# A change to a kernel

A Trainium2 kernel in raw Bass. Each change is traced through the code before it is run; then its result is given, and at the end why.

## The inputs

From the reference program:

~~~python
kernel_name = 'mk_perceiver_d2_seqx_r8_4eccc6'
~~~

The reference program's inputs, by name, type and shape:

~~~text
x: float32 [8, 32, 256]
ctx_2048: float32 [8, 512, 256]
mask_BxS2_bk0: bool [8, 512]
L0_attn_norm_w: float32 [256]
L0_attn_norm_b: float32 [256]
L0_attn_x_proj_w: float32 [256, 256]
L0_attn_dt_proj_w: float32 [256, 128]
L0_attn_dt_proj_b: float32 [256]
L0_attn_A_log: float32 [256, 64]
L0_attn_D_param: float32 [256]
L0_attn_out_proj_w: float32 [256, 256]
L0_ffn_gate_w: float32 [256, 64]
L0_ffn_bias: float32 [64]
L0_ffn_w_gate: float32 [64, 256, 96]
L0_ffn_w_up: float32 [64, 256, 96]
L0_ffn_w_down: float32 [64, 96, 256]
L0_ffn_ws_gate: float32 [256, 96]
L0_ffn_ws_up: float32 [256, 96]
L0_ffn_ws_down: float32 [96, 256]
L1_xattn_Wq: float32 [256, 256]
L1_xattn_bq: float32 [256]
L1_xattn_Wkv: float32 [256, 512]
L1_xattn_bkv: float32 [512]
L1_xattn_Wp: float32 [256, 256]
L1_xattn_bp: float32 [256]
L1_attn_W_in: float32 [1024, 256]
L1_attn_conv_w: float32 [512, 1, 4]
L1_attn_conv_b: float32 [512]
L1_attn_W_out: float32 [256, 512]
L1_attn_W_mlp1: float32 [1024, 256]
L1_attn_W_mlp2: float32 [256, 1024]
L1_ffn_gate_weight: float32 [16, 256]
L1_ffn_w_gate: float32 [16, 256, 176]
L1_ffn_w_up: float32 [16, 256, 176]
L1_ffn_w_down: float32 [16, 176, 256]
L1_ffn_ws_gate: float32 [256, 352]
L1_ffn_ws_up: float32 [256, 352]
L1_ffn_ws_down: float32 [352, 256]
~~~

## The kernel

This version passes the check below. Parts that the changes do not touch are left out, as marked.

~~~python
import concourse.bass as bass
from concourse import mybir
from contextlib import ExitStack
F32 = mybir.dt.float32
BF16 = mybir.dt.bfloat16
F16 = mybir.dt.float16
I32 = mybir.dt.int32
ALU = mybir.AluOpType
ACT = mybir.ActivationFunctionType
AX = mybir.AxisListType
ds = bass.ds
P = 128
B, L, D = 8, 32, 256
T = B * L
TC = T // P
KC = D // P
S = 512
# ... lines 18 to 22 left out
N = 64
# ... lines 24 to 37 left out
H, HD = 16, 16
# ... lines 39 to 41 left out
class Steps:
    def __init__(self, eng, sem):
        self.eng, self.sem, self.n = eng, sem, 0
    def __call__(self, ins):
        self.n += 1
        ins.then_inc(self.sem, 1)
        self.eng.wait_ge(self.sem, self.n)
class LayerNorm:
# ... lines 50 to 58 left out
    def vector(self, dve, step, out, in_, done=None, each=None):
# ... lines 60 to 66 left out
        nc.vector.tensor_scalar(self.ve[:, :], self.mv[:, :, 1], LN_EPS, None, ALU.add).then_inc(self.var_ready, 1)
# ... lines 68 to 81 left out
        else:
            last.then_inc(done, 1)
# ... lines 84 to 92 left out
def keep_warm(nc, g, bank, count, width=4):
    moving = g["onesb"][:, :].unsqueeze(1).to_broadcast([P, width, P])
    for _ in range(count):
        nc.tensor.matmul(bank[:, 0:width * P].rearrange("p (a b) -> p a b", a=width), g["identb"][:, :], moving,
                         start=True, stop=True)
# ... lines 98 to 103 left out
    def sem(name):
        return ctx.enter_context(nc.semaphore(name))
# ... lines 106 to 108 left out
    g["ident"] = sb("ident", [P, P])
# ... lines 110 to 112 left out
    g["before"] = sb("before_bf16", [P, P], BF16)
    g["zeros"] = sb("zeros", [P, P])
# ... lines 115 to 121 left out
def xattn0_stage(nc, d, g):
    ctx, sb, banks, sem = scope(nc)
    x, ident, identb = g["x"], g["ident"], g["identb"]
    with ctx:
# ... lines 126 to 139 left out
        ps = banks("a_psum")
        ln = LayerNorm(nc, sb, sem, "a_ln")
        chain = sem("a_dve_chain")
# ... lines 143 to 157 left out
        with nc.Block() as block:
# ... lines 159 to 172 left out
            def _(pool):
# ... lines 174 to 181 left out
                nc.gpsimd.affine_select(out=g["before"][:, :], in_=g["before"][:, :], compare_op=ALU.is_gt, fill=0.0,
                                        base=0, pattern=[[1, P]], channel_multiplier=-1).then_inc(consts, 1)
                pool.wait_ge(consts, 9)
            @block.vector
            def _(dve):
# ... lines 187 to 191 left out
                step(nc.vector.tensor_scalar(negm[:, :, :], mask[:, :, :], NEG, -NEG, ALU.mult, ALU.add))
                step(nc.vector.tensor_reduce(valid[:, :], mask[:, :, :], AX.X, ALU.max))
                for t in range(TC):
# ... lines 195 to 197 left out
                    step(nc.vector.tensor_tensor(sc[:, t, :], sc[:, t, :], negm[:, t, :], ALU.add))
                    nc.vector.tensor_reduce(nmax[:, t:t + 1], sc[:, t, :], AX.X, ALU.max,
                                            negate=True).then_inc(max_ready, 1)
                for t in range(TC):
                    dve.wait_ge(exp_ready, t + 1)
                    step(nc.vector.reciprocal(rden[:, t:t + 1], den[:, t:t + 1]))
                    step(nc.vector.tensor_tensor(rden[:, t:t + 1], rden[:, t:t + 1], valid[:, t:t + 1], ALU.mult))
                    dve.wait_ge(read_ready, t + 1)
                    step(nc.vector.scalar_tensor_tensor(x[:, t, :], ps[:, 6 + t, 0:D], rden[:, t:t + 1], x[:, t, :],
                                                        ALU.mult, ALU.add))
            @block.scalar
            def _(act):
                ln.scalar(act)
                act.wait_ge(xnT_psum, 1)
                nc.scalar.activation(xnT[:, :, :], ps[:, 7, :].rearrange("p (k t) -> p k t", k=KC),
                                     ACT.Copy).then_inc(xnT_ready, 1)
# ... lines 214 to 217 left out
                for t in range(TC):
                    act.wait_ge(expT_psum, t + 1)
                    nc.scalar.activation(exT[:, t, :, :], ps[:, 2 + t, :].rearrange("p (c q) -> p c q", q=P),
                                         ACT.Copy).then_inc(expT_ready, 1)
            @block.tensor
            def _(pe):
                pe.wait_ge(consts, 9)
                pe.wait_ge(xn_ready, 1)
                transpose_tokens(nc, ps[:, 7, :], xn, ident).then_inc(xnT_psum, 1)
# ... lines 227 to 235 left out
                for t in range(TC):
                    pe.wait_ge(exp_ready, t + 1)
                    for c in range(S // P):
                        last = nc.tensor.transpose(ps[:, 2 + t, c * P:(c + 1) * P], ex[:, t, c * P:(c + 1) * P],
                                                   ident[:, :])
# ... lines 241 to 247 left out
                            last = nc.tensor.matmul(ps[j * L:(j + 1) * L, 6 + t, 0:D], exT[:, t, c, j * L:(j + 1) * L],
                                                    ctxk[:, b * (S // P) + c, :], start=(c == 0), stop=(c == S // P - 1))
                    last.then_inc(read_ready, 1)
def scan_stage(nc, d, g):
    ctx, sb, banks, sem = scope(nc)
    x, ident = g["x"], g["ident"]
    DCH = D // P
# ... lines 255 to 261 stand in the diff
        outwT = sb("b_outwT", [P, KC, D])
        cols = sb("b_cols", [P, 4, DCH])
        A = sb("b_A", [P, DCH, N])
        z = sb("b_z", [P, TC, D])
        zn = sb("b_zn", [P, TC, D])
        znT = sb("b_znT", [P, KC, T])
        zDT = sb("b_zDT", [P, KC, T])
        drT = sb("b_drT", [P, T])
        dtT = sb("b_dtT", [P, DCH, T])
        dtxT = sb("b_dtxT", [P, DCH, T])
        dtx = sb("b_dtx", [P, TC, D])
        bc = sb("b_bc", [P, TC, 2 * N])
        cT = sb("b_cT", [N, T])
        bdiag = [sb(f"b_bdiag{t}", [P, N, P]) for t in range(TC)]
# ... lines 276 to 285 stand in the diff
        w_in = sem("b_w_in")
        zn_ready = sem("b_zn_ready")
        zT_psum = sem("b_zT_psum")
        znT_ready = sem("b_znT_ready")
        proj_psum = sem("b_proj_psum")
        drT_ready = sem("b_drT_ready")
        bc_ready = sem("b_bc_ready")
        dt_psum = sem("b_dt_psum")
        cT_psum = sem("b_cT_psum")
        cT_ready = sem("b_cT_ready")
        cT_stored = sem("b_cT_stored")
        cb_in = sem("b_cb_in")
        spe_ready = sem("b_spe_ready")
        spu_ready = sem("b_spu_ready")
        spl_ready = sem("b_spl_ready")
        dt_ready = sem("b_dt_ready")
# ... lines 302 to 308 stand in the diff
        dA_ready = sem("b_dA_ready")
# ... lines 310 to 316 stand in the diff
        yT_ready = sem("b_yT_ready")
        out_psum = sem("b_out_psum")
        spent_before = g["spent"]
# ... lines 320 to 340 stand in the diff
                for dst, name in ((xpT, "xprojT"), (dtwT, "dtwT"), (cols, "cols0"), (A, "A_log"), (outwT, "outwT")):
                    sp.dma_start(dst[:], d[name]).then_inc(w_in, 16)
                sp.wait_ge(cT_ready, 1)
                sp.dma_start(d["c_scratch"], cT[:, :]).then_inc(cT_stored, 16)
                sp.wait_ge(cT_stored, 16)
                src = d["c_scratch"].rearrange("(g n) t -> g (n t)", n=NT)
                for q in range(4):
                    part = slice(q * TILES // 4, (q + 1) * TILES // 4)
                    sp.dma_start(cb[:, part, :], src[part, :].partition_broadcast(P)).then_inc(cb_in, 16)
                    sp.wait_ge(cb_in, 16 * (q + 1))
            @block.gpsimd
            def _(pool):
                for spent in spent_before:
                    pool.sem_clear(spent)
                for s in range(2):
# ... lines 356 to 372 stand in the diff
                lnA.vector(dve, step, z, x)
                lnB.vector(dve, step, zn, z)
                nc.vector.tensor_copy(lnA.std[:, :], lnB.rstd[:, :]).then_inc(zn_ready, 1)
                dve.wait_ge(w_in, 80)
                dve.wait_ge(zT_psum, 1)
                for k in range(KC):
                    step(nc.vector.tensor_scalar(znT[:, k, :], ps[:, 0, k * T:(k + 1) * T], cols[:, 0, k:k + 1],
                                                 cols[:, 1, k:k + 1], ALU.mult, ALU.add))
                    step(nc.vector.tensor_scalar(zDT[:, k, :], ps[:, 1, k * T:(k + 1) * T], cols[:, 3, k:k + 1],
                                                 None, ALU.mult))
                nc.vector.tensor_copy(lnA.std[:, :], lnB.rstd[:, :]).then_inc(znT_ready, 1)
                dve.wait_ge(proj_psum, 1)
                nc.vector.tensor_copy(drT[:, :], ps[:, 2, 0:T]).then_inc(drT_ready, 1)
# ... lines 386 to 445 stand in the diff
                lnA.scalar(act)
                lnB.scalar(act)
                act.wait_ge(w_in, 80)
                astep(nc.scalar.activation(A[:, :, :], A[:, :, :], ACT.Exp))
                astep(nc.scalar.activation(A[:, :, :], A[:, :, :], ACT.Copy, scale=-1.0))
                act.wait_ge(dt_psum, 1)
                for k in range(DCH):
                    astep(nc.scalar.activation(sp_l[:, k, :], ps[:, 4, k * T:(k + 1) * T], ACT.Abs,
                                               bias=cols[:, 2, k:k + 1]))
# ... lines 455 to 477 stand in the diff
                pe.wait_ge(zn_ready, 1)
                transpose_tokens(nc, ps[:, 0, :], zn, ident)
                transpose_tokens(nc, ps[:, 1, :], z, ident).then_inc(zT_psum, 1)
                keep_warm(nc, g, ps[:, 7, :], 13)
                pe.wait_ge(znT_ready, 1)
                pe.wait_ge(w_in, 80)
                for k in range(KC):
                    nc.tensor.matmul(ps[:, 2, 0:T], xpT[:, k, 0:RANK], znT[:, k, :], start=(k == 0), stop=(k == KC - 1))
                for t in range(TC):
                    for k in range(KC):
                        last = nc.tensor.matmul(ps[:, 3, t * 2 * N:(t + 1) * 2 * N], znT[:, k, t * P:(t + 1) * P],
# ... lines 489 to 491 left out
                for k in range(DCH):
                    last = nc.tensor.matmul(ps[:, 4, k * T:(k + 1) * T], dtwT[:, k * P:(k + 1) * P], drT[:, :],
                                            start=True, stop=True)
                last.then_inc(dt_psum, 1)
                pe.wait_ge(bc_ready, 1)
                for t in range(TC):
# ... lines 498 to 556 stand in the diff
        self.shared, self.unroll = shared, unroll
    def parts(self, w, width):
        n = KC * width
        return (w[:, 0:n].rearrange("p (k f) -> p k f", k=KC), w[:, n:2 * n].rearrange("p (k f) -> p k f", k=KC),
                w[:, 2 * n:].rearrange("p (c m) -> p c m", m=D))
MOE1 = Moe("f", NG1, EPG1, W1, W1, 1)
def row_chunks(width):
    return [(c, min(P, width - c * P)) for c in range(-(-width // P))]
def route1_logits(nc, dve, step, r, sem_max):
    dve.wait_ge(r.logits_ready, 1)
    step(nc.vector.tensor_reduce(r.nmax[:, :], r.logits_psum, AX.X, ALU.max, negate=True))
    step(nc.vector.tensor_tensor(r.scores[:, :, :], r.logits_psum,
                                 r.nmax[:, :].unsqueeze(2).to_broadcast([P, TC, E1]), ALU.add))
    nc.vector.tensor_copy(r.logit[:, :, :], r.scores[:, :, :]).then_inc(sem_max, 1)
def route1(nc, dve, step, r, sem_exp, g):
    dve.wait_ge(sem_exp, 1)
    step(nc.vector.tensor_reduce(r.sum[:, :], r.scores[:, :, :], AX.X, ALU.add))
    step(nc.vector.reciprocal(r.sum[:, :], r.sum[:, :]))
    step(nc.vector.tensor_tensor(r.ext[:, :, 0:E1], r.scores[:, :, :],
                                 r.sum[:, :].unsqueeze(2).to_broadcast([P, TC, E1]), ALU.mult))
# ... lines 577 to 585 left out
PAIRS = GRP // 2
# ... lines 587 to 595 left out
def route0(nc, step, r, sem_sel, sem_w):
    step(nc.vector.tensor_tensor(r.ext[:, :, 0:E0], r.scores[:, :, :],
                                 r.bias[:, :].unsqueeze(1).to_broadcast([P, TC, E0]), ALU.add))
# ... lines 599 to 603 left out
    step(nc.vector.tensor_tensor(r.gext[:, :, 0:G0], r.m8[:, :, :, 0], r.m8[:, :, :, 1], ALU.add))
# ... lines 605 to 608 left out
    step(nc.vector.tensor_scalar(r.gneg[:, :, :], r.gmask[:, :, :], NEG, -NEG, ALU.mult, ALU.add))
    e4 = r.ext[:, :, 0:E0].rearrange("p t (q e) -> p t q e", q=G0)
    step(nc.vector.tensor_tensor(e4, e4, r.gmask[:, :, :].unsqueeze(3).to_broadcast([P, TC, G0, per]), ALU.mult))
    step(nc.vector.tensor_tensor(e4, e4, r.gneg[:, :, :].unsqueeze(3).to_broadcast([P, TC, G0, per]), ALU.add))
# ... lines 613 to 617 left out
    step(nc.vector.tensor_scalar(r.pos[:, :, :], r.sel[:, :, :], -FAR, FAR, ALU.mult, ALU.add))
# ... lines 619 to 624 left out
def moe0_stage(nc, d, g):
    ctx, sb, banks, sem = scope(nc)
    x, ident = g["x"], g["ident"]
    XT, GU, AT, ST, OUT, ACC = range(6)
    with ctx:
# ... lines 630 to 663 left out
        late = sb("w0_late", [P, 2, SLOT0])
        g["w0"] = g["w0"] + [late[:, s, :] for s in range(2)]
        ps = banks("c_psum")
# ... lines 667 to 671 left out
        out_psum = ps[:, OUT, :].rearrange("p (q c) -> p q c", q=PAIRS)
# ... lines 673 to 675 left out
        chain = sem("c_dve_chain")
# ... lines 677 to 710 left out
        with nc.Block() as block:
# ... lines 712 to 721 left out
            def _(pool):
                nc.gpsimd.memset(r.ext[:, :, E0:], NEG).then_inc(pads_ready, 1)
                nc.gpsimd.memset(r.gext[:, :, G0:], NEG).then_inc(pads_ready, 1)
                nc.gpsimd.iota(slot_i[:, :], [[1, CAP0]], base=0, channel_multiplier=0).then_inc(slots_ready, 1)
# ... lines 726 to 731 left out
                nc.gpsimd.tensor_tensor(xr[:, :, :], xn[:, :, :], xp[0][:, :, :], ALU.subtract).then_inc(rest_ready, 1)
                pool.wait_ge(part_ready, 2)
                pool.wait_ge(rest_ready, 1)
                nc.gpsimd.tensor_tensor(xp[2][:, :, :], xr[:, :, :], xp[1][:, :, :], ALU.subtract).then_inc(part_ready, 1)
# ... lines 736 to 746 left out
            def _(dve):
# ... lines 748 to 758 left out
                nc.vector.tensor_tensor(r.pos[:, :, :], r.pos[:, :, :], count_psum, ALU.add).then_inc(pos_ready, 1)
# ... lines 760 to 781 left out
                def keep_out(grp):
# ... lines 783 to 785 left out
                    nc.vector.tensor_copy(out[grp % 2][:, :, :], out_psum).then_inc(out_ready, 1)
# ... lines 787 to 800 left out
            def _(act):
                ln.scalar(act)
                act.wait_ge(xnT_done, 1)
                nc.scalar.activation(xnT[:, :, :], ps[:, OUT, :].rearrange("p (k t) -> p k t", k=KC),
                                     ACT.Copy).then_inc(xnT_ready, 1)
                act.wait_ge(xn_ready, 1)
                nc.scalar.activation(xp[0][:, :, :], xn[:, :, :], ACT.Copy).then_inc(part_ready, 1)
# ... lines 808 to 815 left out
                nc.scalar.activation(xp[1][:, :, :], xr[:, :, :], ACT.Copy).then_inc(part_ready, 1)
                act.wait_ge(shared_aT_done, 1)
                nc.scalar.activation(shared_aT[:, :, :], at_psum, ACT.Copy).then_inc(shared_aT_ready, 1)
                act.wait_ge(pads_ready, 6)
                def keep_gathered(grp):
# ... lines 821 to 823 left out
                    nc.scalar.activation(xT[grp % 2][:, :, 0:SLOTS], xt_psum, ACT.Copy).then_inc(xT_ready, 1)
# ... lines 825 to 829 left out
                def keep_aT(grp):
# ... lines 831 to 833 left out
                    nc.scalar.activation(aT[grp % 2][:, :, :], at_psum, ACT.Copy).then_inc(aT_ready, 1)
# ... lines 835 to 842 left out
            def _(pe):
                keep_warm(nc, g, ps[:, 7, :], 14)
                nc.tensor.matmul(ps[:, ACC, :].rearrange("p (a b) -> p a b", a=4), g["zeros"][:, :],
                                 g["zeros"][:, :].unsqueeze(1).to_broadcast([P, 4, P]), start=True, stop=False,
                                 skip_group_check=True)
                pe.wait_ge(xn_ready, 1)
                transpose_tokens(nc, ps[:, OUT, :], xn, ident).then_inc(xnT_done, 1)
# ... lines 850 to 860 left out
                for t in range(TC):
                    for u, part in ((0, gate_s), (1, up_s)):
                        at = t * GU0 + u * F0
# ... lines 864 to 878 left out
                    last = nc.tensor.matmul(count_psum[:, t, :], g["before"][:, :], r.selb[:, t, :], start=(t == 0), stop=True)
# ... lines 880 to 937 left out
                def add_back(grp):
                    pe.wait_ge(back_ready, grp + 1)
                    pe.wait_ge(out_ready, grp + 1)
                    for q in range(PAIRS):
                        for t in range(TC):
                            last = nc.tensor.matmul(acc[t], back[grp % 3][:, q, t * P:(t + 1) * P], out[grp % 2][:, q, :],
                                                    start=False, stop=(grp == NGRP - 1 and q == PAIRS - 1),
                                                    skip_group_check=True)
# ... lines 946 to 958 left out
def moe_stage(nc, d, g, moe):
    ctx, sb, banks, sem = scope(nc)
    x, ident = g["x"], g["ident"]
    nm = moe.name
    experts, top = E1, K1
    W, UN = moe.width, moe.unroll
    rc = row_chunks(W)
    rc_shared = row_chunks(moe.shared)
    with ctx:
# ... lines 968 to 986 left out
        ps = banks(nm + "_psum")
# ... lines 988 to 992 left out
        chain = sem(nm + "_dve_chain")
# ... lines 994 to 1020 left out
        with nc.Block() as block:
# ... lines 1022 to 1054 left out
            def _(act):
                ln.scalar(act)
                act.wait_ge(xnT_psum, 1)
                nc.scalar.activation(xnT[:, :, :], ps[:, 6, :].rearrange("p (k t) -> p k t", k=KC),
                                     ACT.Copy).then_inc(xnT_ready, 1)
# ... lines 1060 to 1089 left out
            def _(pe):
                keep_warm(nc, g, ps[:, 7, :], 17)
                pe.wait_ge(xn_ready, 1)
                transpose_tokens(nc, ps[:, 6, :], xn, ident).then_inc(xnT_psum, 1)
# ... lines 1094 to 1153 left out
def quantize_queries(nc, step, src, scaled, out, rest, s, rs, absmax, qs, done):
    f3, i3, q3, r3 = (a[:, :, :].rearrange("p t (h e) -> p (t h) e", e=HD) for a in (src, scaled, out, rest))
    axes = [P, TC * H, HD]
    step(nc.vector.tensor_reduce(absmax, f3, AX.X, ALU.max, apply_absolute_value=True))
# ... lines 1158 to 1173 left out
    nc.vector.tensor_copy(columns(2)[0], q3).then_inc(done, 1)
def kv_stage(nc, d, g):
    ctx, sb, banks, sem = scope(nc)
    x, ident, identb = g["x"], g["ident"], g["identb"]
    STEPS = NKC // KPS
    KEYS = KPS * P
    with ctx:
# ... lines 1181 to 1204 left out
        ps = banks("k_psum")
# ... lines 1206 to 1211 left out
        w_in = sem("k_w_in")
        bias_in = sem("k_bias_in")
        cT_in = [sem(f"k_ctxT_in{s}") for s in range(2)]
        chain = sem("k_dve_chain")
# ... lines 1216 to 1241 left out
        with nc.Block() as block:
            @block.sync
            def _(sp):
                sp.dma_start(bkv[:, :], d["bkv"]).then_inc(bias_in, 16)
                for dst, name in ((wq, "wq"), (bq, "bq"), (wkv, "wkv")):
                    sp.dma_start(dst[:], d[name]).then_inc(w_in, 16)
                for s in range(2):
                    sp.dma_start(cT[s][:, :, :], d["ctxT"][:, :, s * KEYS:(s + 1) * KEYS]).then_inc(cT_in[s], 16)
                def load(m, s, i, more):
                    if more:
# ... lines 1252 to 1255 left out
                        sp.dma_start(cT[s][:, :, :], d["ctxT"][:, :, ds(ahead, KEYS)]).then_inc(cT_in[s], 16)
                all_steps(sp, load)
            @block.vector
            def _(dve):
# ... lines 1260 to 1263 left out
                dve.wait_ge(w_in, 48)
# ... lines 1265 to 1275 left out
                def quantize_keys(m, s, i, more):
# ... lines 1277 to 1286 left out
                    nc.vector.tensor_tensor(i4, k4, rs4.unsqueeze(3).to_broadcast([P, KPS, H, HD]), ALU.mult).then_inc(k_read, 1)
# ... lines 1288 to 1290 left out
                    nc.vector.tensor_tensor(kq[s][:, :, :].rearrange("p c (h e) -> p (c h) e", e=HD), i3,
                                            sc[:, :].unsqueeze(2).to_broadcast([P, KPS * H, HD]), ALU.mult).then_inc(kq_ready, 1)
                    if isinstance(m, int) and m == STEPS - 1:
# ... lines 1294 to 1296 left out
                        nc.vector.tensor_tensor(rest[s][:, :, :], kq[s][:, :, :], parts[s][:, 0],
                                                ALU.subtract).then_inc(rest_ready, 1)
# ... lines 1299 to 1301 left out
                        nc.vector.tensor_tensor(parts[s][:, 2], rest[s][:, :, :], parts[s][:, 1],
                                                ALU.subtract).then_inc(part2_ready, 1)
# ... lines 1304 to 1313 left out
            def _(pool):
                nc.gpsimd.memset(bias_rows[:, :], 0.0).then_inc(bias_ready, 1)
                pool.wait_ge(bias_in, 16)
                for q in range(K_PARTS - 1):
                    pool.wait_ge(bias_ready, 2 + 2 * q)
                    nc.gpsimd.tensor_tensor(bias_rest[q][:, :], ([bkv] + bias_rest)[q][:, :], bias_part[q][:, :],
                                            ALU.subtract).then_inc(bias_ready, 1)
                pool.sem_inc(rest_ready, 2)
                def split(m, s, i, more):
# ... lines 1323 to 1325 left out
                    nc.gpsimd.tensor_tensor(rest[s][:, :, :], kq[s][:, :, :], parts[s][:, 0], ALU.subtract).then_inc(rest_ready, 1)
                    pool.wait_ge(part1_ready, m + 1)
                    nc.gpsimd.tensor_tensor(parts[s][:, 2], rest[s][:, :, :], parts[s][:, 1], ALU.subtract).then_inc(part2_ready, 1)
                all_steps(pool, split)
            @block.scalar
            def _(act):
# ... lines 1332 to 1334 left out
                nc.scalar.activation(bias_part[0][:, :], bkv[:, :], ACT.Copy).then_inc(bias_ready, 1)
                for q in range(1, K_PARTS):
                    act.wait_ge(bias_ready, 1 + 2 * q)
                    nc.scalar.activation(bias_part[q][:, :], bias_rest[q - 1][:, :], ACT.Copy).then_inc(bias_ready, 1)
                    if q == 1:
                        act.wait_ge(xnT_psum, 1)
                        nc.scalar.activation(xnT[:, :, :], ps[:, 4, :].rearrange("p (k t) -> p k t", k=KC),
                                             ACT.Copy).then_inc(xnT_ready, 1)
                act.wait_ge(bias_ready, 2 * K_PARTS)
                for q in range(K_PARTS):
                    row = slice(32 * q, 32 * q + 1)
                    nc.scalar.activation(bias_rows[row, :], bias_part[q][row, :], ACT.Copy).then_inc(bias_ready, 1)
# ... lines 1347 to 1349 left out
                def copy_values(m, s):
                    act.wait_ge(kv_psum, m + 1)
                    nc.scalar.activation(v[:, ds(m * KPS, KPS), :], psum_kv(s, 1), ACT.Copy).then_inc(v_read, 1)
                def copy_turned(m, s, i):
                    act.wait_ge(kT_psum, m + 3)
                    act.wait_ge(kT_stored[s], i * 16 + 16)
                    nc.scalar.activation(kT[s][:, :, :], psT[s], ACT.Copy).then_inc(kT_ready, 1)
                def store(m, s):
                    act.wait_ge(kT_ready, m + 3)
                    act.dma_start(g["kT_store"][:, :, ds(m * KEYS, KEYS)], kT[s][:, :, :]).then_inc(kT_stored[s], 16)
                def split(m, s, i, more):
                    act.wait_ge(kq_ready, m + 1)
                    act.wait_ge(kT_psum, m + 1)
                    nc.scalar.activation(parts[s][:, 0], kq[s][:, :, :], ACT.Copy).then_inc(part0_ready, 1)
# ... lines 1364 to 1370 left out
                    nc.scalar.activation(parts[s][:, 1], rest[s][:, :, :], ACT.Copy).then_inc(part1_ready, 1)
# ... lines 1372 to 1380 left out
            def _(pe):
# ... lines 1382 to 1384 left out
                transpose_tokens(nc, ps[:, 4, :], xn, ident).then_inc(xnT_psum, 1)
                pe.wait_ge(xnT_ready, 1)
                pe.wait_ge(w_in, 48)
# ... lines 1388 to 1392 left out
                def project(m, s, i):
                    pe.wait_ge(cT_in[s], i * 16 + 16)
                    pe.wait_ge(k_read, m + 1)
                    pe.wait_ge(v_read, m + 1)
                    for part in range(2):
                        cols = slice(part * D, (part + 1) * D)
                        for j in range(KPS):
                            for k in range(KC):
                                nc.tensor.matmul(psum_kv(s, part)[:, j, :], cT[s][:, k, j * P:(j + 1) * P], wkv[:, k, cols],
                                                 start=(k == 0), stop=False)
                            last = nc.tensor.matmul(psum_kv(s, part)[:, j, :], g["onesb"][0:K_PARTS * 32, :],
                                                    bias_rows[:, cols], start=False, stop=True)
                    last.then_inc(kv_psum, 1)
# ... lines 1406 to 1425 left out
def xattn1_stage(nc, d, g):
    ctx, sb, banks, sem = scope(nc)
    x, ident, identb = g["x"], g["ident"], g["identb"]
    QT = 4
    QUARTER = NK // QT
# ... lines 1431 to 1438 left out
    RING = tuple(j for j in BY_PE if j < 2) + ("values",) + tuple(j for j in BY_PE if j >= 2)
    TURN_BANK = 6
    with ctx:
# ... lines 1442 to 1467 left out
        ps = banks("d_psum")
        flat = ps[:, :, :].rearrange("p a b -> p (a b)")
        flatb = flat.bitcast(BF16)
        chain = sem("d_dve_chain")
        w_in = sem("d_w_in")
# ... lines 1473 to 1498 left out
        out_psum = sem("d_out_psum")
# ... lines 1500 to 1514 left out
        with nc.Block() as block:
            @block.sync
            def _(sp):
# ... lines 1518 to 1525 left out
                for dst, name in ((wp, "wp"), (bp, "bp")):
                    sp.dma_start(dst[:], d[name]).then_inc(w_in, 16)
# ... lines 1528 to 1542 left out
            def _(pool):
# ... lines 1544 to 1546 left out
                def scale_values(m, s):
                    cols = slice(m * HD, (m + 1) * HD)
                    if m >= 2:
                        pool.wait_ge(vh_ready, m - 1)
                    nc.gpsimd.tensor_tensor(vhf[s][:, :, :], g["v"][:, :, cols],
                                            rsv[:, cols].unsqueeze(1).to_broadcast([P, NKC, HD]), ALU.mult).then_inc(vhf_ready, 1)
                def round_head(m, s):
                    scale_values(m, s)
                    for j in range(APH):
# ... lines 1556 to 1562 left out
                        nc.gpsimd.tensor_scalar(tile_of(r, j), e[j], lift[t][:, f:f + 1], HALF_ULP_ONE, ALU.mult,
                                                ALU.add).then_inc(r_ready, 1)
# ... lines 1565 to 1567 left out
            def _(dve):
# ... lines 1569 to 1577 left out
                def value_scale():
                    dve.wait_ge(vall_ready, 1)
                    step(nc.vector.tensor_scalar(sv[:, :], vall[:, :], 1.0 / 127.0, 1e-8, ALU.mult, ALU.max))
                    nc.vector.reciprocal(rsv[:, :], sv[:, :]).then_inc(rsv_ready, 1)
                def search(m, j):
# ... lines 1583 to 1586 left out
                    if f == QT - 1:
                        dve.wait_ge(nm_ready, m * APH + (j + 1))
                        nc.vector.tensor_tensor_scan(mb[:, t, m, :], nm[:, t, m, :], log255[:, :], NEG, ALU.min,
                                                     ALU.add).then_inc(mb_ready, 1)
                def copy_even(m, j):
# ... lines 1592 to 1595 left out
                    nc.vector.tensor_scalar(pT[1 - m % 2][:, t, f * CPQ:(f + 1) * CPQ, :].rearrange("p c q -> p (c q)"),
                                            turn_tile(m, j), -HALF_ULP_ONE, None, ALU.add).then_inc(even_copied, 1)
# ... lines 1598 to 1621 left out
                nc.vector.tensor_tensor(dm[:, :, :, :], mb[:, :, :, QT - 1:QT].to_broadcast([P, TC, H, QT]), nm[:, :, :, :],
                                        ALU.subtract).then_inc(dm_ready, 1)
# ... lines 1624 to 1633 left out
                dve.wait_ge(w_in, 32)
                step(nc.vector.tensor_tensor(x[:, :, :], x[:, :, :], bp[:, :].unsqueeze(1).to_broadcast([P, TC, D]), ALU.add))
                dve.wait_ge(out_psum, 1)
                step(nc.vector.tensor_tensor(x[:, :, :], x[:, :, :], ps[:, 1, :].rearrange("p (t c) -> p t c", t=TC), ALU.add))
            @block.scalar
            def _(act):
                act.preload_act_table(ACT.Exp)
                for b in (0, 2):
                    act.wait_ge(qT_psum, b + 1)
                    nc.scalar.activation(qT[0:QROWS, b * HPB:(b + 1) * HPB, :],
                                         flatb[0:QROWS, b * HPB * T:(b + 1) * HPB * T]
                                         .rearrange("p (h t) -> p h t", h=HPB), ACT.Copy).then_inc(qTa_ready, 1)
# ... lines 1646 to 1656 left out
                def copy_odd(m, j):
# ... lines 1658 to 1661 left out
                    nc.scalar.activation(pT[1 - m % 2][:, t, f * CPQ:(f + 1) * CPQ, :].rearrange("p c q -> p (c q)"),
                                         turn_tile(m, j), ACT.Copy, bias=-HALF_ULP_ONE).then_inc(odd_copied, 1)
# ... lines 1664 to 1673 left out
                nc.scalar.activation(oT[:, :, :], ps[:, 0, :].rearrange("p (k t) -> p k t", k=KC),
                                     ACT.Copy).then_inc(oT_ready, 1)
            @block.tensor
            def _(pe):
# ... lines 1678 to 1687 left out
                def scores(m, j):
# ... lines 1689 to 1693 left out
                    for b in range(QUARTER // 512):
                        at = f * QUARTER + b * 512
# ... lines 1696 to 1698 left out
                def bank_free(m, use):
                    at = m * len(RING) + RING.index(use) - 2
# ... lines 1701 to 1747 left out
                transpose_tokens(nc, ps[:, 0, :], o, ident).then_inc(oT_psum, 1)
# ... lines 1749 to 1754 left out
                last.then_inc(out_psum, 1)
def rms_norm(nc, dve, step, out, in_, ss, root_ready, count, done):
# ... lines 1757 to 1760 left out
    nc.vector.tensor_tensor(out[:, :, :], in_[:, :, :], ss[:, :, 1:2].to_broadcast([P, TC, D]), ALU.mult).then_inc(done, 1)
def conv_stage(nc, d, g):
    ctx, sb, banks, sem = scope(nc)
    x, ident = g["x"], g["ident"]
    EC = INNER // P
    MC = MLP // P
    with ctx:
        w_in = g["w_inT"]
# ... lines 1769 to 1784 left out
        ps = banks("e_psum")
        ln = LayerNorm(nc, sb, sem, "e_ln")
        chain = sem("e_dve_chain")
# ... lines 1788 to 1799 left out
        out_psum = sem("e_out_psum")
# ... lines 1801 to 1916 left out
    ctx, sb, banks, sem = scope(nc)
# ... lines 1918 to 1925 left out
    ctx, sb, banks, sem = scope(nc)
# ... lines 1927 to 2013 left out
~~~

## The check

Each version is built for the chip and then run in the instruction-level simulator with its race detector on. The run must end, and the outputs must be finite and agree with the reference within bounds. A version can fail by a data race, a semaphore race, a deadlock, NaN or inf, wrong values, a read of memory that it has not written, or a refusal by the build. The simulator fills memory that was never written with NaN and refuses most reads of bytes that still belong to an earlier tile. The race detector takes semaphore waits and drains, with what follows from them, as order. Queue order serves between TensorE's matmuls and transposes, except in the row-tile case below; on another engine it does not order a compute instruction's write after an earlier compute instruction's read, whatever the distance. It also counts as data races, when nothing orders them, two engines on one PSUM bank and 32-partition quadrant, reads included; two matmuls from different row tiles of one tiling mode into one bank and quadrant; and two Pool instructions in which different Q7 cores both read or both write the same 16 partitions, the cores being counted from each operand's start partition. A wait on an engine's compute instruction covers its earlier compute instructions. Most reads of SBUF or PSUM bytes last written under another tensor's name are refused, padding included.

## Change 1, to the kernel above

~~~diff
--- before.py
+++ after.py
@@ -255,7 +255,9 @@
     NT = 4
     TILES = N // NT
     UN = 4
-    EDGES = (0, 2 * NT, N // 2, 13 * NT, N)
+    CHUNK = 2 * NT
+    POOLED = 10 * NT
+    SPARE = 3
     with ctx:
         xpT = sb("b_xprojT", [P, KC, D])
         dtwT = sb("b_dtwT", [P, D])
@@ -276,10 +278,11 @@
         cb = sb("b_cb", [P, TILES, TC * NT * P])
         dA = [sb(f"b_dA{s}", [P, TC * NT * P]) for s in range(2)]
         h = [sb(f"b_h{s}", [P, TC * NT * P]) for s in range(UN)]
-        sp_abs, sp_e, sp_u, sp_l, sp_z = (h[s][:, q * DCH * T:(q + 1) * DCH * T].rearrange("p (c t) -> p c t", c=DCH)
-                                          for s, q in ((0, 0), (0, 1), (1, 0), (1, 1), (2, 0)))
+        sp_relu, sp_z, sp_r, sp_q = (h[s][:, q * DCH * T:(q + 1) * DCH * T].rearrange("p (c t) -> p c t", c=DCH)
+                                     for s in range(2) for q in range(2))
         yT = sb("b_yT", [P, DCH, T])
         ps = banks("b_psum")
+        sp_e, sp_l, sp_u, sp_d = (ps[:, b, :].rearrange("p (c t) -> p c t", c=DCH) for b in range(4))
         lnA, lnB = LayerNorm(nc, sb, sem, "b_lnA"), LayerNorm(nc, sb, sem, "b_lnB")
         chain = sem("b_dve_chain")
         achain = sem("b_act_chain")
@@ -302,7 +305,6 @@
         dtxT_ready = sem("b_dtxT_ready")
         dtx_psum = sem("b_dtx_psum")
         dtx_ready = sem("b_dtx_ready")
-        diag_ready = sem("b_diag_ready")
         edges_ready = sem("b_edges_ready")
         A_ready = sem("b_A_ready")
         u_ready = sem("b_u_ready")
@@ -310,7 +312,7 @@
         h_ready = sem("b_h_ready")
         hc_ready = sem("b_hc_ready")
         pair_ready = sem("b_pair_ready")
-        late_diag_ready = sem("b_late_diag_ready")
+        pool_diag_ready = sem("b_pool_diag_ready")
         act_diag_ready = sem("b_act_diag_ready")
         y_added = sem("b_y_added")
         y_psum = sem("b_y_psum")
@@ -320,21 +322,15 @@
         g["spent"] = [zn_ready, zT_psum, znT_ready, proj_psum, drT_ready, bc_ready, dt_psum, cT_psum, cT_ready, spe_ready,
                       spu_ready, spl_ready, dt_ready, dtxT_ready, dtx_psum, dtx_ready, yT_ready, y_psum, out_psum,
                       y_added, pair_ready, hc_ready, h_ready, dA_ready, u_ready, A_ready,
-                      diag_ready, late_diag_ready, act_diag_ready, edges_ready, chain, achain, w_in,
+                      pool_diag_ready, act_diag_ready, edges_ready, chain, achain, w_in,
                       cT_stored, cb_in, lnA.var_ready, lnA.std_ready, lnB.var_ready, lnB.std_ready]
-        def tiles_of(eng, body):
-            for c in range(DCH):
-                base = c * TILES
-                with eng.Fori(0, TILES // UN - 1) as i:
-                    for s in range(UN):
-                        body(c, i * UN + s, i * UN + (base + s), s, True)
-                for s in range(UN):
-                    n = TILES - UN + s
-                    body(c, n, base + n, s, s < UN - 2)
-        def diagonal(eng, done, t, lo, hi):
+        def tiles_of(body):
+            for m in range(DCH * TILES):
+                body(m // TILES, m % TILES, m, m % UN)
+        def diagonals(t, lo, hi):
             axes = [P, hi - lo, P]
-            eng.tensor_tensor(bdiag[t][:, lo:hi, :], ident[:, :].unsqueeze(1).to_broadcast(axes),
-                              bc[:, t, lo:hi].unsqueeze(2).to_broadcast(axes), ALU.mult).then_inc(done, 1)
+            return nc.gpsimd.tensor_tensor(bdiag[t][:, lo:hi, :], ident[:, :].unsqueeze(1).to_broadcast(axes),
+                                           bc[:, t, lo:hi].unsqueeze(2).to_broadcast(axes), ALU.mult)
         with nc.Block() as block:
             @block.sync
             def _(sp):
@@ -356,17 +352,17 @@
                     edge = dA[s][:, :].rearrange("p (s t) -> p s t", t=L)[:, :, 0:1]
                     nc.gpsimd.memset(edge, 0.0).then_inc(edges_ready, 1)
                 pool.wait_ge(bc_ready, 1)
-                for lo, hi in (EDGES[1:3], EDGES[2:4]):
+                for lo in range(0, POOLED, CHUNK):
                     for t in range(TC):
-                        diagonal(nc.gpsimd, late_diag_ready, t, lo, hi)
-                def scale_by_c(c, n, m, s, more):
-                    if c == 0 and s == 0:
-                        pool.wait_ge(cb_in, n * (16 // UN) + 16)
+                        diagonals(t, lo, lo + CHUNK).then_inc(pool_diag_ready, 1)
+                def scale_by_c(c, n, m, s):
+                    if c == 0:
+                        pool.wait_ge(cb_in, n // (TILES // 4) * 16 + 16)
                     pool.wait_ge(h_ready, m + (UN + 1))
                     hv = h[s][:, :].rearrange("p (t n q) -> p t n q", t=TC, n=NT)
-                    cv = cb[:, ds(n, 1), :].rearrange("p o (n t q) -> p (o t) n q", t=TC, n=NT)
+                    cv = cb[:, n:n + 1, :].rearrange("p o (n t q) -> p (o t) n q", t=TC, n=NT)
                     nc.gpsimd.tensor_tensor(hv, hv, cv, ALU.mult).then_inc(hc_ready, 1)
-                tiles_of(pool, scale_by_c)
+                tiles_of(scale_by_c)
             @block.vector
             def _(dve):
                 step = Steps(dve, chain)
@@ -386,60 +382,48 @@
                 nc.vector.tensor_copy(bc[:, :, :], ps[:, 3, 0:T].rearrange("p (t n) -> p t n", t=TC)).then_inc(bc_ready, 1)
                 dve.wait_ge(cT_psum, 1)
                 nc.vector.tensor_copy(cT[:, :], ps[0:N, 5, 0:T]).then_inc(cT_ready, 1)
-                dve.wait_ge(bc_ready, 1)
-                for t in range(TC):
-                    diagonal(nc.vector, diag_ready, t, *EDGES[0:2])
                 dve.wait_ge(spe_ready, DCH)
-                nc.vector.tensor_scalar(sp_u[:, :, :], sp_e[:, :, :], 1.0, None, ALU.add).then_inc(spu_ready, 1)
-                dve.wait_ge(spu_ready, 1)
-                step(nc.vector.tensor_scalar(sp_abs[:, :, :], sp_u[:, :, :], 1.0, None, ALU.subtract))
-                step(nc.vector.tensor_scalar(sp_z[:, :, :], sp_abs[:, :, :], 0.0, None, ALU.is_equal))
-                step(nc.vector.tensor_tensor(sp_abs[:, :, :], sp_abs[:, :, :], sp_z[:, :, :], ALU.add))
-                step(nc.vector.reciprocal(sp_abs[:, :, :], sp_abs[:, :, :]))
+                nc.vector.tensor_scalar(sp_u, sp_e, 1.0, None, ALU.add).then_inc(spu_ready, 1)
+                step(nc.vector.tensor_scalar(sp_d, sp_e, 1.0, 1.0, ALU.add, ALU.subtract))
+                step(nc.vector.tensor_scalar(sp_z, sp_d, 0.0, None, ALU.is_equal))
+                step(nc.vector.tensor_tensor(sp_d, sp_d, sp_z, ALU.add))
+                step(nc.vector.reciprocal(sp_r, sp_d))
+                for k in range(DCH):
+                    step(nc.vector.tensor_scalar(sp_relu[:, k, :], ps[:, 4, k * T:(k + 1) * T], cols[:, 2, k:k + 1], 0.0,
+                                                 ALU.add, ALU.max))
                 dve.wait_ge(spl_ready, 1)
-                step(nc.vector.tensor_tensor(sp_abs[:, :, :], sp_abs[:, :, :], sp_l[:, :, :], ALU.mult))
-                step(nc.vector.tensor_tensor(sp_abs[:, :, :], sp_abs[:, :, :], sp_z[:, :, :], ALU.add))
-                step(nc.vector.tensor_tensor(sp_e[:, :, :], sp_e[:, :, :], sp_abs[:, :, :], ALU.mult))
-                for k in range(DCH):
-                    step(nc.vector.tensor_scalar(sp_z[:, k, :], ps[:, 4, k * T:(k + 1) * T], cols[:, 2, k:k + 1], 0.0,
-                                                 ALU.add, ALU.max))
-                nc.vector.tensor_tensor(dtT[:, :, :], sp_z[:, :, :], sp_e[:, :, :], ALU.add).then_inc(dt_ready, 1)
+                step(nc.vector.tensor_tensor(sp_d, sp_l, sp_r, ALU.mult))
+                step(nc.vector.tensor_tensor(sp_q, sp_d, sp_z, ALU.add))
+                step(nc.vector.tensor_tensor(sp_d, sp_e, sp_q, ALU.mult))
+                nc.vector.tensor_tensor(dtT[:, :, :], sp_d, sp_relu, ALU.add).then_inc(dt_ready, 1)
                 dve.wait_ge(dt_ready, 1)
                 nc.vector.tensor_tensor(dtxT[:, :, :], dtT[:, :, :], znT[:, :, :], ALU.mult).then_inc(dtxT_ready, 1)
                 dve.wait_ge(dtx_psum, 1)
                 nc.vector.tensor_copy(dtx[:, :, :], ps[:, 6, :].rearrange("p (t c) -> p t c", t=TC)).then_inc(dtx_ready, 1)
                 dve.wait_ge(dtx_ready, 1)
                 nc.vector.tensor_copy(lnA.std[:, :], lnB.rstd[:, :]).then_inc(h_ready, UN)
-                def scan(c, n, m, s, more):
+                def scan(m):
+                    s = m % UN
                     dve.wait_ge(u_ready, m + 1)
                     dve.wait_ge(dA_ready, m * NT + NT)
                     dve.wait_ge(y_added, m + 1)
                     nc.vector.tensor_tensor_scan(h[s][:, :], dA[s % 2][:, :], ps[:, 2 * (s % 2):2 * (s % 2) + 2, :]
                                                  .rearrange("p a b -> p (a b)"), 0.0, ALU.mult, ALU.add).then_inc(h_ready, 1)
-                def pair(c, n, m, s):
+                def pair(m, s):
                     dve.wait_ge(hc_ready, m + 1)
                     hv = h[s][:, :].rearrange("p (t n q) -> p t n q", t=TC, n=NT)
                     nc.vector.tensor_tensor(hv[:, :, 0:NT // 2], hv[:, :, 0:NT // 2], hv[:, :, NT // 2:NT],
                                             ALU.add).then_inc(pair_ready, 1)
-                def scan_ahead(c, n, m, s, more):
-                    if more:
-                        scan(c, n + 1, m + 1, (s + 1) % UN, True)
-                    pair(c, n, m, s)
-                for c in range(DCH):
-                    base = c * TILES
-                    if c == 0:
-                        scan(c, 0, base, 0, True)
-                    with dve.Fori(0, TILES // UN - 1) as i:
-                        for s in range(UN):
-                            scan_ahead(c, i * UN + s, i * UN + (base + s), s, True)
-                    for s in range(UN):
-                        n = TILES - UN + s
-                        scan_ahead(c, n, base + n, s, s < UN - 1 or c < DCH - 1)
-                for c in range(DCH):
-                    dve.wait_ge(y_psum, c + 1)
-                    nc.vector.tensor_copy(yT[:, c, :], ps[:, 4 + c, 0:T]).then_inc(yT_ready, 1)
+                def scan_ahead(c, n, m, s):
+                    if m + 1 < DCH * TILES:
+                        scan(m + 1)
+                    pair(m, s)
+                scan(0)
+                tiles_of(scan_ahead)
+                dve.wait_ge(y_psum, DCH)
+                nc.vector.tensor_copy(yT[:, DCH - 1, :], ps[:, 4 + DCH - 1, 0:T]).then_inc(yT_ready, 1)
                 dve.wait_ge(out_psum, 1)
-                step(nc.vector.tensor_tensor(x[:, :, :], x[:, :, :], ps[:, 6, :].rearrange("p (t c) -> p t c", t=TC), ALU.add))
+                step(nc.vector.tensor_tensor(x[:, :, :], x[:, :, :], ps[:, 6:8, 0:D], ALU.add))
             @block.scalar
             def _(act):
                 astep = Steps(act, achain)
@@ -455,23 +439,31 @@
                 for k in range(DCH):
                     nc.scalar.activation(sp_e[:, k, :], sp_l[:, k, :], ACT.Exp, scale=-1.0).then_inc(spe_ready, 1)
                 act.wait_ge(spu_ready, 1)
-                nc.scalar.activation(sp_l[:, :, :], sp_u[:, :, :], ACT.Ln).then_inc(spl_ready, 1)
+                nc.scalar.activation(sp_l, sp_u, ACT.Ln).then_inc(spl_ready, 1)
                 act.preload_act_table(ACT.Exp)
                 act.wait_ge(bc_ready, 1)
-                for t in range(TC):
-                    with act.Fori(EDGES[3], EDGES[4]) as n:
-                        nc.scalar.activation(bdiag[t][:, ds(n, 1), :], ident[:, :].unsqueeze(1), ACT.Copy,
-                                             scale=bc[:, t, ds(n, 1)]).then_inc(act_diag_ready, 1)
+                late = [(n, t) for n in range(POOLED, N) for t in range(TC)]
+                def diagonal(n, t):
+                    nc.scalar.activation(bdiag[t][:, n:n + 1, :], ident[:, :].unsqueeze(1), ACT.Copy,
+                                         scale=bc[:, t, n:n + 1]).then_inc(act_diag_ready, 1)
+                first = 2 * TC * NT
+                for n, t in late[:first]:
+                    diagonal(n, t)
                 act.wait_ge(dt_ready, 1)
                 act.wait_ge(edges_ready, 2)
-                def decay(c, n, m, s, more):
+                def decay(c, n, m, s):
                     act.wait_ge(h_ready, m + (UN - 1))
                     out = dA[s % 2][:, :].rearrange("p (t n b l) -> p t n b l", t=TC, n=NT, l=L)
                     src = dtT[:, c, :].rearrange("p (t b l) -> p t b l", t=TC, l=L)[:, :, :, 1:L]
                     for j in range(NT):
                         nc.scalar.activation(out[:, :, j, :, 1:L], src, ACT.Exp,
-                                             scale=A[:, c, ds(n * NT + j, 1)]).then_inc(dA_ready, 1)
-                tiles_of(act, decay)
+                                             scale=A[:, c, n * NT + j:n * NT + j + 1]).then_inc(dA_ready, 1)
+                    for at in late[first + m * SPARE:first + (m + 1) * SPARE]:
+                        diagonal(*at)
+                    if m == TILES + UN:
+                        act.wait_ge(y_psum, 1)
+                        nc.scalar.activation(yT[:, 0, :], ps[:, 4, 0:T], ACT.Copy).then_inc(yT_ready, 1)
+                tiles_of(decay)
             @block.tensor
             def _(pe):
                 keep_warm(nc, g, ps[:, 7, :], 18)
@@ -498,59 +490,53 @@
                     last = nc.tensor.transpose(ps[0:N, 5, t * P:(t + 1) * P], bc[:, t, N:2 * N], ident[:, :])
                 last.then_inc(cT_psum, 1)
                 pe.wait_ge(spl_ready, 1)
-                keep_warm(nc, g, ps[:, 7, :], 30)
+                keep_warm(nc, g, ps[:, 7, :], 20)
                 pe.wait_ge(dtxT_ready, 1)
                 for t in range(TC):
                     for k in range(DCH):
                         last = nc.tensor.transpose(ps[:, 6, t * D + k * P:t * D + (k + 1) * P],
                                                    dtxT[:, k, t * P:(t + 1) * P], ident[:, :])
                 last.then_inc(dtx_psum, 1)
+                for c in range(DCH):
+                    last = nc.tensor.matmul(ps[:, 4 + c, 0:T], ident[:, :], zDT[:, c, :], start=True, stop=False,
+                                            skip_group_check=True)
+                last.then_inc(y_added, UN)
                 pe.wait_ge(dtx_ready, 1)
-                pe.wait_ge(diag_ready, TC)
-                pe.wait_ge(cT_ready, 1)
-                def drive(c, n, m, s):
+                def drive(m):
+                    c, n, s = m // TILES, m % TILES, m % UN
+                    if c == 0 and n * NT < POOLED:
+                        pe.wait_ge(pool_diag_ready, (n * NT // CHUNK + 1) * TC)
+                    elif c == 0:
+                        pe.wait_ge(act_diag_ready, (n * NT + NT - POOLED) * TC)
                     for t in range(TC):
                         last = nc.tensor.matmul(ps[:, 2 * (s % 2) + t, :], dtx[:, t, c * P:(c + 1) * P],
-                                                bdiag[t][:, ds(n * NT, NT), :], start=True, stop=True)
+                                                bdiag[t][:, n * NT:n * NT + NT, :], start=True, stop=True)
                     last.then_inc(u_ready, 1)
-                def sum_states(c, n, m, s, more):
-                    if more:
+                def project(c):
+                    pe.wait_ge(yT_ready, c + 1)
+                    for t in range(TC):
+                        last = nc.tensor.matmul(ps[:, 6 + t, 0:D], yT[:, c, t * P:(t + 1) * P], outwT[:, c, :],
+                                                start=(c == 0), stop=(c == DCH - 1))
+                    return last
+                def sum_states(c, n, m, s):
+                    if m + 2 < DCH * TILES:
                         pe.wait_ge(h_ready, m + (UN + 1))
-                        nxt = c, n + 2
-                        if isinstance(n, int) and n + 2 >= TILES:
-                            nxt = c + 1, n + 2 - TILES
-                        drive(*nxt, m + 2, s)
+                        drive(m + 2)
+                    elif m + 2 == DCH * TILES:
+                        project(0)
                     pe.wait_ge(pair_ready, m + 1)
                     hv = h[s][:, :].rearrange("p (t n q) -> p n t q", t=TC, n=NT)
                     for j in range(NT // 2):
                         last = nc.tensor.matmul(ps[:, 4 + c, 0:T], ident[:, :], hv[:, j], start=False, stop=False,
                                                 skip_group_check=True)
                     last.then_inc(y_added, 1)
-                for c in range(DCH):
-                    base = c * TILES
-                    first = nc.tensor.matmul(ps[:, 4 + c, 0:T], ident[:, :], zDT[:, c, :], start=True, stop=False,
-                                             skip_group_check=True)
-                    if c == 0:
-                        first.then_inc(y_added, UN)
-                    if c == 0:
-                        for n in range(2):
-                            drive(c, n, base + n, n)
-                        pe.wait_ge(late_diag_ready, 2 * TC)
-                        pe.wait_ge(act_diag_ready, TC * (EDGES[4] - EDGES[3]))
-                    with pe.Fori(0, TILES // UN - 1) as i:
-                        for s in range(UN):
-                            sum_states(c, i * UN + s, i * UN + (base + s), s, True)
-                    for s in range(UN):
-                        n = TILES - UN + s
-                        sum_states(c, n, base + n, s, s < UN - 2 or c < DCH - 1)
-                    nc.tensor.matmul(ps[:, 4 + c, 0:T], g["zeros"][:, :], zDT[:, c, :], start=False, stop=True,
-                                     skip_group_check=True).then_inc(y_psum, 1)
-                pe.wait_ge(yT_ready, DCH)
-                for t in range(TC):
-                    for k in range(DCH):
-                        last = nc.tensor.matmul(ps[:, 6, t * D:(t + 1) * D], yT[:, k, t * P:(t + 1) * P], outwT[:, k, :],
-                                                start=(k == 0), stop=(k == DCH - 1))
-                last.then_inc(out_psum, 1)
+                    if n == TILES - 1:
+                        nc.tensor.matmul(ps[:, 4 + c, 0:T], g["zeros"][:, :], zDT[:, c, :], start=False, stop=True,
+                                         skip_group_check=True).then_inc(y_psum, 1)
+                for m in range(2):
+                    drive(m)
+                tiles_of(sum_states)
+                project(1).then_inc(out_psum, 1)
 class Moe:
     def __init__(self, name, groups, per, width, shared, unroll):
         self.name, self.groups, self.per, self.width = name, groups, per, width
~~~

### Trace

1. Hunks in order.
 - Constants: `EDGES` gives way to `CHUNK`=8, `POOLED`=40, `SPARE`=3.
 - Softplus scratch: `sp_relu, sp_z, sp_r, sp_q` are halves of `h[0]`, `h[1]`. `sp_e, sp_l, sp_u, sp_d` are PSUM banks 0, 1, 2, 3.
 - Semaphores: `diag_ready` and `late_diag_ready` go; `pool_diag_ready` comes and joins `g["spent"]`.
 - `tiles_of` is unrolled, m = 0..31 (TILES=16, DCH=2).
 - Pool: 10 diagonal builds, then `scale_by_c` with static indices.
 - DVE: its diagonals and the wait on `bc_ready` go; softplus is rewritten; `yT[:,1]` only; the last add reads banks 6 and 7.
 - ACT: 48 diagonals, the first 16 before the decays and the rest spread among them; `yT[:,0]` at m=20.
 - PE: both zDT matmuls move up, the `cT_ready` wait goes, per-tile diagonal waits come, `project` fills banks 6 and 7.

2. Shapes. The generator yields four views of 512 fp32 from the 1024-wide h tiles. A PSUM bank holds 512 fp32, split (c=2, t=256). All eight are fp32 [128,2,256] with start partition 0. Every new `tensor_tensor` has at most one PSUM input: `sp_d + sp_z`, `sp_l * sp_r`, `sp_e * sp_q`, `sp_d + sp_relu`. VectorE may take one tensor input from PSUM according to the Trainium skill's PSUM page, so all are legal.

3. Does ACT overwrite banks 1 and 0 too early? `Abs` writes bank 1 after `act.wait_ge(dt_psum, 1)`. PE's dt matmuls need drT, whose copy comes after the stepped DVE reads of banks 0 and 1. Independently, PE passed `znT_ready`, an increment later than those reads, before issuing them. DVE can meanwhile be in bank 3 (bc) or 5 (cT), PE in 5, and ACT in 4, 1, 0: disjoint.

4. Does DVE write banks 2 and 3 over its own pending reads? The bc copy reads bank 3 and increments `bc_ready`; the DVE wait on it is gone. PE does `pe.wait_ge(bc_ready, 1)` before the transposes ending in `cT_psum`, and DVE has `dve.wait_ge(cT_psum, 1)`. That covers the bc copy and the older drT copy of bank 2.

5. Concurrent softplus. After `spu_ready`=1, ACT's Ln reads bank 2 and writes bank 1. DVE touches bank 0 to 3, then 3, then bank 4 for `sp_relu`. No bank is shared. The Ln overwrites `sp_l`, read by Exp; Exp's `spe_ready` goes to DVE, which returns `spu_ready`, so the read is finished. `dve.wait_ge(spl_ready, 1)` stands before the bank 1 read. In-place reuse of `sp_d` is stepped each time.

6. Values: d=(e+1)-1, z=[d==0], r=1/(d+z), result e*(l*r+z)+relu. For e=0.5: d=0.5, l=0.405, factor 0.811, product 0.405. For tiny e: d=0, z=1, l=0, product e. The formula is the old one, with the two additions fused. Even if the intermediate were unrounded, the error would be about one fp32 ulp of 1.

7. PE's moved zDT matmuls write banks 4 and 5. The readers were ACT Abs and DVE relu (4) and DVE's cT copy (5). The removed `cT_ready` wait matters here: `pe.wait_ge(dtxT_ready, 1)` is on a later DVE instruction and covers the cT copy and the relu reads; DVE's own `spe_ready` wait covers Abs. DVE may read bank 6 for dtx meanwhile, which is another bank. `start=True` clears the bits of each y bank once; later matmuls accumulate with start=False. `last` adds 4 to `y_added`.

8. `drive(0)` writes banks 0, 1 and `drive(1)` banks 2, 3, after `dtx_ready`, which is later than all softplus use. `drive(m+2)` needs `h_ready` m+5. The count starts at 4, so m+5 means scan m has finished, which read the same pair.

9. Diagonals. Pool increments by 2 per eight-state chunk, total 10. n=0 and 1 wait 2, n=5 waits (20//8+1)*2=6, n=9 waits 10. ACT order is (n,t): n=10 waits 8, n=11 16, n=12 24, n=15 48, exactly the list length. All increments of each semaphore come from one engine.

10. Could the spread ACT diagonals deadlock? After decay m there are min(48, 16+3(m+1)). drive(12) needs decay 2, drive(13) decay 5, drive(14) decay 7, drive(15) decay 10. Decay 10 waits `h_ready` 13, scan 8, which needs no drive later than drive(8). The dependence runs backwards in m each time, so there is no cycle.

11. Ring over h and dA. scan(m) waits `y_added` m+1: for m=0..3 the initial 4 suffices; m=4 needs 5, i.e. sum 0. For m=31 it needs 32, i.e. sum 27, the last reader of h[3]. decay(m) waits m+3: m=2 needs 5, scan 0, freeing dA[0]. scan(m+1) precedes pair(m) on DVE, and drive(m+1) is issued in sum_states(m-1) before its pair wait, which pair(m-1) has already served. The h[0], h[1] softplus reads complete before scan 0 and 1 by the steps and `dt_ready`. Edge memsets reach DVE through ACT's `edges_ready` 2 and then `dA_ready`.

12. Pool and cb: at c=0, n=0..3 wait 16, n=4..7 32, n=12..15 64. SP waits between its four loads, so the counts are unambiguous.

13. `yT_ready` now has two producers. ACT at m=20 waits `y_psum` 1, from sum_states(15), then reads bank 4 while PE is in 5 and in 0..3. PE's `project(0)` at m=30 waits 1. Could DVE's increment meet that wait? DVE needs `y_psum` 2, issued at m=31 after `project(0)` passed. So only ACT's can. `project(1)` waits 2, needing both. ACT's wait at m=20 needs nothing from its own later decays: scan 15 and its predecessors use decays up to 15.

14. `project` writes bank 6 (dtx long read, `dtx_ready` waited) and bank 7 (only PE warmers). Start at c=0, stop at c=1, and no intervening start in either. DVE reads `ps[:, 6:8, 0:D]` = [128,2,256], matching x, after `out_psum`. outwT is under `w_in` 80.

15. Names and cleanup: every body takes (c,n,m,s); `diagonal` is local to ACT; no printed line still uses `EDGES`, `diag_ready` or `late_diag_ready`. SBUF does not grow and one semaphore is saved.

16. Weighing: no fault survives. The riskiest new access is DVE and ACT both computing in banks 0 to 3, with `sp_d` over the bc bank; it is closed by `dve.wait_ge(cT_psum, 1)` and by the disjoint banks between `spu_ready` and `spl_ready`. Next is the two-producer `yT_ready`, ordered through `y_psum`. The forecast is a pass, with left-out lines the remaining doubt.

Verdict before the run: it passes the check (chance of passing: 88 in 100).

### Result

The version passed the check. It also gave the right result on a Trainium2 chip.

## Why change 1 passed

A near version failed with a data race:

~~~text
PsumBankConflict: PSUM bank conflict (core 0): DVE READ(b_psum) and the earlier Activation READ(b_psum) both use PSUM bank 4, partitions 0-31, and nothing orders them: the earlier instruction is Activation instruction #11 and engine DVE is only synchronized with Activation instructions through #8.
Prior Instruction I-666 : ACT Activation wait:S[b_dt_psum]>=1 out=[dt.float32@b_psum_set+512:[[4096, 128], [1, 256]]] in=[dt.float32@b_psum_set+2048:[[4096, 128], [1, 256]], dt.float32@b_cols_set+4:[[8, 128], [1, 1]], 1, 0] func=ActivationFunctionType.Abs  update:S[b_act_chain]++1
[cut]
~~~

From that version to this one:

~~~diff
--- before.py
+++ after.py
@@ -383,15 +383,13 @@
                 dve.wait_ge(cT_psum, 1)
                 nc.vector.tensor_copy(cT[:, :], ps[0:N, 5, 0:T]).then_inc(cT_ready, 1)
-                dve.wait_ge(dt_psum, 1)
+                dve.wait_ge(spe_ready, DCH)
+                nc.vector.tensor_scalar(sp_u, sp_e, 1.0, None, ALU.add).then_inc(spu_ready, 1)
+                step(nc.vector.tensor_scalar(sp_d, sp_e, 1.0, 1.0, ALU.add, ALU.subtract))
+                step(nc.vector.tensor_scalar(sp_z, sp_d, 0.0, None, ALU.is_equal))
+                step(nc.vector.tensor_tensor(sp_d, sp_d, sp_z, ALU.add))
+                step(nc.vector.reciprocal(sp_r, sp_d))
                 for k in range(DCH):
                     step(nc.vector.tensor_scalar(sp_relu[:, k, :], ps[:, 4, k * T:(k + 1) * T], cols[:, 2, k:k + 1], 0.0,
                                                  ALU.add, ALU.max))
-                dve.wait_ge(spe_ready, DCH)
-                nc.vector.tensor_scalar(sp_u, sp_e, 1.0, None, ALU.add).then_inc(spu_ready, 1)
-                dve.wait_ge(spu_ready, 1)
-                step(nc.vector.tensor_scalar(sp_d, sp_u, 1.0, None, ALU.subtract))
-                step(nc.vector.tensor_scalar(sp_z, sp_d, 0.0, None, ALU.is_equal))
-                step(nc.vector.tensor_tensor(sp_d, sp_d, sp_z, ALU.add))
-                step(nc.vector.reciprocal(sp_r, sp_d))
                 dve.wait_ge(spl_ready, 1)
                 step(nc.vector.tensor_tensor(sp_d, sp_l, sp_r, ALU.mult))
~~~

The place most easily broken is PSUM bank 4, which holds the dt projection. ACT's two `ACT.Abs` activations read it, and DVE reads it again for `sp_relu`. Both wait on PE's matmuls, but that does not order ACT against DVE. The protecting line is `dve.wait_ge(spe_ready, DCH)`, now ahead of every softplus instruction on DVE. The `spe_ready` increments sit on ACT's two Exp instructions, which follow the Abs pair. By the check's rule, a wait on an engine's compute instruction covers its earlier compute instructions.

The near version had only `dve.wait_ge(dt_psum, 1)` before the `sp_relu` loop. Its message names ACT #11, I-666. The input offset 2048 is the start of bank 4 and the cols offset 4 is `cols[:, 2, 0:1]`, so this is the k=0 Abs. The DVE read is likely the first `sp_relu`. DVE was synchronized only through #8.

The rule comes from the check: two engines on one bank and quadrant, reads included. The Trainium skill's PSUM page measures ScalarE-read against VectorE-read as a real collision on trn2.

The rewrite also makes `sp_d` from `sp_e` (bank 0). The near version read `sp_u` (bank 2) there, while ACT's `Ln` could read the same bank. That was likely a second conflict, not run.

The trace in hindsight. The forecast was right. Step 7 decided it with "DVE's own spe_ready wait covers Abs", supported by step 5's list of disjoint banks. Step 16 ranked banks 0 to 3 as riskiest, while the near run broke in bank 4. Step 13 is incomplete: `pair(15)` stands behind `scan(16)` on DVE, so ACT's wait at m=20 also rests on decay 16, which is still earlier than 20. The recounts hold: 10 pool increments, 48 ACT diagonals, and decays 2, 5, 7 and 10 for drives 12 to 15. The simulator pass settles the two-producer `yT_ready` and the absence of deadlock there; the separate chip run gave right values.

To carry over. When scratch moves into PSUM and instructions are reordered, check for each bank that any two engines reading it are ordered against each other, and not merely both after the matmul that filled it.
